# A change to a kernel

A Trainium2 kernel in raw Bass. Each change is traced through the code before it is run; then its result is given, and at the end why.

## The inputs

From the reference program:

~~~python
kernel_name = 'mk_audio_tower_d2_tok_audfeat512_r4_96edc5'
~~~

The reference program's inputs, by name, type and shape:

~~~text
x: float32 [32, 375, 64]
L0_tok_kernel: float32 [9, 64, 128]
L0_tok_bias: float32 [128]
L0_attn_We1: float32 [512, 128]
L0_attn_be1: float32 [512]
L0_attn_We2: float32 [128, 512]
L0_attn_be2: float32 [128]
L0_attn_Wk1: float32 [512, 128]
L0_attn_bk1: float32 [512]
L0_attn_Wk2: float32 [256, 512]
L0_attn_bk2: float32 [256]
L0_ffn_ln_g: float32 [128]
L0_ffn_ln_b: float32 [128]
L0_ffn_attn_w: float32 [128, 128]
L0_ffn_attn_b: float32 [128]
L0_ffn_gate_w: float32 [8, 128]
L0_ffn_fc1_w: float32 [8, 512, 128]
L0_ffn_fc1_b: float32 [8, 512]
L0_ffn_fc2_w: float32 [8, 128, 512]
L0_ffn_fc2_b: float32 [8, 128]
L0_ffn_next_w: float32 [128, 128]
L0_ffn_next_b: float32 [128]
L1_attn_qkv_w: float32 [384, 128]
L1_attn_qkv_b: float32 [384]
L1_attn_out_w: float32 [128, 128]
L1_attn_out_b: float32 [128]
L1_ffn_Wr: float32 [8, 128]
L1_ffn_br: float32 [8]
L1_ffn_W1: float32 [8, 128, 256]
L1_ffn_b1: float32 [8, 256]
L1_ffn_W2: float32 [8, 256, 128]
L1_ffn_b2: float32 [8, 128]
~~~

## The kernel

This version passes the check below. Parts that the changes do not touch are left out, as marked.

~~~python
from contextlib import ExitStack
import numpy as np
import concourse.bass as bass
from concourse import mybir
F32 = mybir.dt.float32
F32R = mybir.dt.float32r
I32 = mybir.dt.int32
ALU = mybir.AluOpType
ACT = mybir.ActivationFunctionType
AX = mybir.AxisListType
NB, L_IN, CIN = 32, 375, 64
TAPS = 9
L = L_IN - TAPS + 1
D = 128
CH, TP = 3, 124
NT = CH * TP
TLAST = L - 2 * TP
XW = NT + TAPS + 1
XPAD = XW + 2
NPAIR = (TAPS + 1) // 2
NH, HD = 8, 16
E0, H0 = 8, 512
E1, H1 = 8, 256
EPS_LN = 1e-5
EPS_TOK = 1e-7
W2_BANK = (2, 3, 3, 3, 2, 3, 2, 3)
LAM_HALF = 1.0 / (1.0 + 1e-7)
FACTOR = HD ** -0.5
WEIGHTS = [("conv", NPAIR * D), ("k2", 4 * 2 * D), ("e2", 4 * D), ("attn", D), ("next", D), ("v", D),
           ("out", D), ("router", D), ("b2", D), ("w2", E1 * 2 * D), ("ident", D), ("ones", D)]
SPLIT = [("k1", 512), ("e1", 512), ("qk", 8 * D), ("w1", E1 * H1)]
COLS = [("bk1", 4), ("be1", 4), ("bk2", 2), ("ln_g", 1), ("ln_b", 1), ("attn_b", 1), ("qkb", 8), ("b1", 16),
        ("qneg", 1), ("kneg", 1)]
ROWS = [("tok_b", D), ("be2", D), ("next_b", D), ("vb", D), ("out_b", D), ("br", E1), ("before", E1 * E1)]
FFW = H0 + H0 + 4 + 1
def offsets(parts):
    at, n = {}, 0
    for name, width in parts:
        at[name] = (n, n + width)
        n += width
    return at, n
W_AT, W_N = offsets(WEIGHTS)
S_AT, S_N = offsets(SPLIT)
C_AT, C_N = offsets(COLS)
R_AT, R_N = offsets(ROWS)
SCHEDULE = """
a.window b.norm1 b.turn1 a.split_fc1 b.qk0 b.qk1 a.conv b.qk2 a.tanh b.qk3 b.values a.norm1 b.s0 b.s1 a.turn1
b.s2 b.s3 a.hid0 b.s4 a.hid1 b.s5 b.s6 a.hid2 b.s7 b.s8 a.hid3 b.s9 a.queries b.s10 b.s11 a.keys b.maxT b.st0
a.emb b.st1 a.scores b.st2 b.st3 a.exp b.st4 b.st5 a.probsT b.av0 a.attend b.st6 b.st7 a.norm2 b.av1 b.ctx
a.turn2 b.ctxT a.attn b.proj b.turn2 a.fc1_0 b.router b.top2 a.fc1_1 b.first a.fc1_2 b.e0 b.e1 a.fc1_3 b.combT
b.e2 a.fc2 b.bias a.last b.e3 b.e4 a.gelu b.e5 b.e6 a.result b.e7
""".split()
class Signal:
    def __init__(self, sem, per):
        self.sem, self.per = sem, per
    def at(self, b, count):
        return b * self.per + count
    def through(self, b):
        return b * self.per + self.per
    def before(self, b):
        return b * self.per
def later(b):
    return not (isinstance(b, int) and b == 0)
def weave(a, b):
    streams = {"a": a, "b": b}
    ahead = {k: next(v) if v is not None else None for k, v in streams.items()}
    for step in SCHEDULE:
        while ahead[step[0]] == step:
            ahead[step[0]] = next(streams[step[0]], None)
    assert ahead == {"a": None, "b": None}, ahead
def tower_kernel(nc, x, weights, split_w, cols, rows, ffw, out):
    with ExitStack() as ctx:
        def sb(name, shape, dt=F32):
            return ctx.enter_context(nc.sbuf_tensor(name, shape, dt))
        def signal(name, per):
            return Signal(ctx.enter_context(nc.semaphore(name)), per)
        W = sb("W", [128, W_N])
        WH = sb("WH", [128, S_N], F32R)
        WL = sb("WL", [128, S_N], F32R)
        C = sb("C", [128, C_N])
        ROW = sb("ROW", [128, R_N])
        GATE = sb("GATE", [128, 16])
        MAGIC = sb("MAGIC", [128, 3], I32)
        def w(name, i=0, width=D):
            lo = W_AT[name][0] + i * width
            return W[:, lo:lo + width]
        def ws(name, i):
            lo = S_AT[name][0] + i * D
            return WH[:, lo:lo + D], WL[:, lo:lo + D]
        def col(name, i=0):
            return C[:, C_AT[name][0] + i:C_AT[name][0] + i + 1]
        def row(name):
            return ROW[0:TP, R_AT[name][0]:R_AT[name][1]]
        def row3(name):
            return row(name).unsqueeze(1).to_broadcast([TP, CH, R_AT[name][1] - R_AT[name][0]])
        ident = w("ident")
        identT = ident[0:TP, 0:TP]
        XX = sb("XX", [128, XW])
        SQ = sb("SQ", [128, XW])
        S4 = sb("S4", [128, XW])
        S8 = sb("S8", [128, XW])
        FW = sb("FW", [128, FFW])
        F1H = sb("F1H", [128, H0], F32R)
        F1L = sb("F1L", [128, H0], F32R)
        smA = sb("smA", [TP, 16, CH])
        stA = sb("stA", [TP, CH, 6])
        mvA = sb("mvA", [TP, CH, 2])
        TOK = sb("TOK", [TP, CH, D])
        HA = sb("HA", [TP, CH, D])
        NA = sb("NA", [TP, CH, D])
        NA2 = sb("NA2", [TP, CH, D])
        XHa = sb("XHa", [128, NT], F32R)
        XLa = sb("XLa", [128, NT], F32R)
        K1 = sb("K1", [128, 4, NT])
        E1t = sb("E1t", [128, 4, NT])
        KQH = sb("KQH", [128, 2, NT], F32R)
        KQL = sb("KQL", [128, 2, NT], F32R)
        EMB = sb("EMB", [TP, CH, D])
        EX = sb("EX", [TP, CH, NT])
        EXT = E1t[0:TP, 0:CH, :]
        XF = sb("XF", [128, NT])
        NTt = sb("NTt", [128, NT])
        XA = sb("XA", [128, NT])
        G0 = K1
        Y0 = sb("Y0", [128, NT])
        NX = sb("NX", [TP, CH, D])
        NG = sb("NG", [TP, CH, D])
        HN = sb("HN", [TP, CH, D])
        smB = sb("smB", [TP, 16, CH])
        stB = sb("stB", [TP, CH, 6])
        mvB = sb("mvB", [TP, CH, 2])
        NBt = sb("NBt", [TP, CH, D])
        XFb = sb("XFb", [128, NT])
        XHb = sb("XHb", [128, NT], F32R)
        XLb = sb("XLb", [128, NT], F32R)
        QKF = sb("QKF", [128, 4, NT])
        QKR = sb("QKR", [128, 4, NT], F32R)
        Q = sb("Q", [128, 4, NT], F32R)
        Q2 = sb("Q2", [128, 4, NT], F32R)
        KZ = sb("KZ", [128, NH, NT], F32R)
        V = sb("V", [TP, CH, NH, 32])
        MX = sb("MX", [TP, NH, CH])
        M = sb("M", [TP, CH, NH, 64])
        ET = sb("ET", [128, NH, CH, NT])
        WS = ET[:, :, :, :].rearrange("p h c t -> p (h c t)")[:, 0:S_N]
        CT = sb("CT", [128, 2, NT])
        RD = sb("RD", [TP, CH, NH])
        CN = sb("CN", [TP, CH, D])
        spare = ET[:, :, :, :].rearrange("p h c t -> p (h c t)")
        G1 = spare[:, 0:4 * NT].rearrange("p (j t) -> p j t", j=4)
        CNT = spare[:, 4 * NT:5 * NT]
        CBT = spare[:, 5 * NT:6 * NT]
        HB = sb("HB", [TP, CH, D])
        LG = sb("LG", [TP, CH, E1])
        PRB = sb("PRB", [TP, CH, E1])
        BEAT = sb("BEAT", [TP, CH, E1, E1])
        TIE = sb("TIE", [TP, CH, E1, E1])
        CNTB = sb("CNTB", [TP, CH, E1])
        CB = sb("CB", [TP, CH, D])
        PA = ctx.enter_context(nc.psum_tensor("PA", [128, 4, 512], F32))
        PB = ctx.enter_context(nc.psum_tensor("PB", [128, 4, 512], F32))
        def tm(bank, P):
            return P[0:TP, bank, 0:CH * D].rearrange("p (c d) -> p c d", c=CH)
        def chunk(tile, c, n=TP):
            return tile[:, c * TP:c * TP + n]
# ... lines 166 to 205 left out
        fc2_mm = signal("fc2_mm", 1)
        y0_out = signal("y0_out", 1)
        next_mm = signal("next_mm", 1)
        next_in = signal("next_in", 1)
        gelu_n = signal("gelu_n", 1)
        hn_ready = signal("hn_ready", 1)
        dveB = signal("dveB", 40)
        n3_ready = signal("n3_ready", 2)
        n3T_mm = signal("n3T_mm", 2)
        xb_hi = signal("xb_hi", 2)
        xb_lo = signal("xb_lo", 2)
        xb_full = signal("xb_full", 2)
        qk_mm = signal("qk_mm", 8)
# ... lines 219 to 233 left out
        ct_out = signal("ct_out", 2)
        ctT_mm = signal("ctT_mm", 2)
        cn_ready = signal("cn_ready", 1)
        cnT_mm = signal("cnT_mm", 1)
        cnT_out = signal("cnT_out", 1)
        out_mm = signal("out_mm", 1)
        hb_ready = signal("hb_ready", 1)
        rt_mm = signal("rt_mm", 1)
        rt_in = signal("rt_in", 1)
        rt_exp = signal("rt_exp", 1)
        cbT_mm = signal("cbT_mm", 1)
        cbT_out = signal("cbT_out", 1)
        b2_mm = signal("b2_mm", 1)
# ... lines 247 to 250 left out
        stored = signal("stored", 32)
        class Chain:
            def __init__(self, eng, sig, b):
                self.eng, self.sig, self.b, self.n = eng, sig, b, 0
            def __call__(self, ins):
                self.n += 1
                ins.then_inc(self.sig.sem, 1)
                self.eng.wait_ge(self.sig.sem, self.b * self.sig.per + self.n)
            def end(self):
                assert self.n == self.sig.per, (self.n, self.sig.per)
        def run_streams(eng, stream_a, stream_b):
            weave(stream_a(0), None)
            with eng.Fori(1, NB) as b:
                weave(stream_a(b), stream_b(b - 1))
            weave(None, stream_b(NB - 1))
        block = ctx.enter_context(nc.Block())
        @block.sync
        def _(sp):
            sp.dma_start(W[:, :], weights).then_inc(loaded.sem, 16)
            sp.dma_start(WS, split_w).then_inc(loaded.sem, 16)
            sp.dma_start(C[:, :], cols).then_inc(loaded.sem, 16)
            sp.dma_start(ROW[:, :], rows).then_inc(loaded.sem, 16)
            def load_x(b):
                if later(b):
                    sp.wait_ge(conv_done.sem, conv_done.before(b))
                    sp.wait_ge(window_sums.sem, window_sums.before(b))
                sp.dma_start(XX[0:CIN, :], x[b, :, 0:XW]).then_inc(x_loaded.sem, 16)
                sp.dma_start(XX[CIN:128, :], x[b, :, 1:XW + 1]).then_inc(x_loaded.sem, 16)
            def load_ffw(b):
                if later(b):
                    sp.wait_ge(y0_out.sem, y0_out.before(b))
                    sp.wait_ge(f1_split.sem, f1_split.before(b))
                sp.dma_start(FW[:, :], ffw[(b // 2) % E0]).then_inc(ffw_loaded.sem, 16)
            def store(b):
                sp.wait_ge(w2_out.sem, w2_out.through(b))
                sp.dma_start(out[b, 0:2 * TP, :].rearrange("(c p) d -> p c d", c=2),
                             HB[:, 0:2, :]).then_inc(stored.sem, 16)
                sp.dma_start(out[b, 2 * TP:L, :], HB[0:TLAST, 2, :]).then_inc(stored.sem, 16)
            load_x(0)
            load_ffw(0)
            load_x(1)
            load_ffw(1)
            with sp.Fori(1, NB - 1) as b:
                load_x(b + 1)
                load_ffw(b + 1)
                store(b - 1)
            store(NB - 2)
            store(NB - 1)
            sp.wait_ge(stored.sem, NB * stored.per)
        @block.gpsimd
        def _(g):
            def gate(i):
                g.tensor_tensor(GATE[:, i:i + 1], GATE[:, 15:16], GATE[:, 15:16], ALU.add)
            def pool_a(b):
                link = Chain(g, poolA, b)
                yield "a.window"
                g.wait_ge(x_loaded.sem, x_loaded.through(b))
                if later(b):
                    g.wait_ge(wsq_done.sem, wsq_done.before(b))
                link(g.tensor_tensor(SQ[:, :], XX[:, :], XX[:, :], ALU.mult))
                link(g.tensor_tensor(S4[:, 0:NT + 4], SQ[:, 0:NT + 4], SQ[:, 2:NT + 6], ALU.add))
                link(g.tensor_tensor(S8[:, 0:NT], S4[:, 0:NT], S4[:, 4:NT + 4], ALU.add))
                g.tensor_tensor(S8[0:CIN, 0:NT], S8[0:CIN, 0:NT], SQ[0:CIN, 8:NT + 8],
                                ALU.add).then_inc(window_sums.sem, 1)
                yield "a.split_fc1"
                g.wait_ge(ffw_loaded.sem, ffw_loaded.through(b))
                if later(b):
                    g.wait_ge(fc1_mm.sem, fc1_mm.before(b))
                gate(8)
                link(g.tensor_scalar(F1H[:, :], FW[:, 0:H0], 1.0, 0.0, ALU.mult, ALU.add))
                g.tensor_tensor(F1L[:, :], FW[:, 0:H0], F1H[:, :], ALU.subtract).then_inc(f1_split.sem, 1)
                link.end()
            def pool_b(b):
                for p in range(4):
                    yield f"b.qk{p}"
                    full, rounded = QKF[:, 2 * (p % 2):2 * (p % 2) + 2, :], QKR[:, 2 * (p % 2):2 * (p % 2) + 2, :]
                    g.wait_ge(qk_full.sem, qk_full.at(b, 2 * p + 2))
                    if p >= 2:
                        g.wait_ge(k_out.sem, k_out.at(b, p - 1))
                    elif later(b):
                        g.wait_ge(k_out.sem, k_out.before(b))
                    gate(2 * p)
                    g.tensor_scalar(rounded[:, 1, :], full[:, 1, :], 1.0, 0.0, ALU.mult,
                                    ALU.add).then_inc(qk_round.sem, 1)
                    g.tensor_scalar(rounded[:, 0, :], full[:, 0, :], 1.0, 0.0, ALU.mult,
                                    ALU.add).then_inc(qk_round.sem, 1)
                    g.wait_ge(qk_round.sem, qk_round.at(b, 2 * p + 2))
                    if later(b):
                        g.wait_ge(q2_out.sem, q2_out.before(b))
                    gate(2 * p + 1)
                    g.tensor_scalar(rounded[:, 0, :], rounded[:, 0, :], col("qneg"), 0.0, ALU.mult,
                                    ALU.add).then_inc(q_signed.sem, 1)
                    g.wait_ge(q_signed.sem, q_signed.at(b, p + 1))
                    g.tensor_tensor(Q[:, p, :], rounded[:, 0, :], full[:, 0, :], ALU.add).then_inc(q_out.sem, 1)
            g.memset(KZ[:, :, :].bitcast(F32), 0.0)
            g.memset(V[:, :, :, HD:32], 0.0)
            g.memset(M[:, :, :, :], 0.0)
            g.memset(CB[:, :, :], 0.0)
            g.memset(GATE[:, :], 0.0)
            g.memset(MAGIC[:, :], 0x5F3759DF).then_inc(zeros_set.sem, 1)
            g.wait_ge(zeros_set.sem, 1)
            g.memset(V[:, :, :, HD:HD + 1], 1.0).then_inc(zeros_set.sem, 1)
            g.wait_ge(loaded.sem, 64)
            run_streams(g, pool_a, pool_b)
        @block.tensor
        def _(pe):
            def mm3(o, wt, xt):
                pe.matmul(o, wt[0], xt[0], start=True, stop=False)
                pe.matmul(o, wt[0], xt[1], start=False, stop=False)
                return pe.matmul(o, wt[1], xt[0], start=False, stop=True)
            def keys(k):
                return TP if k < CH - 1 else TLAST
            def pe_a(b):
                yield "a.window"
                pe.wait_ge(window_sums.sem, window_sums.through(b))
                if later(b):
                    pe.wait_ge(next_in.sem, next_in.before(b))
                for c in range(CH):
                    mm = pe.matmul(tm(0, PA)[:, c, :], chunk(S8, c), w("ones"), start=True, stop=True)
# ... lines 370 to 372 left out
                if later(b):
                    pe.wait_ge(gelu0.sem, gelu0.before(b))
                for c in range(CH):
                    for j in range(NPAIR):
# ... lines 377 to 381 left out
                if later(b):
                    pe.wait_ge(xa_out.sem, xa_out.before(b))
                for c in range(CH):
                    mm = pe.transpose(chunk(PA[:, 2, :], c), NA[:, c, :], identT)
# ... lines 386 to 399 left out
                    mm3(PA[:, 3 - j % 2, 0:NT], ws("e1", j), (XHa[:, :], XLa[:, :])).then_inc(e1_mm.sem, 1)
# ... lines 401 to 442 left out
                pe.matmul(PA[:, 2, 0:NT], w("attn"), NTt[:, :], start=True, stop=True).then_inc(at_mm.sem, 1)
# ... lines 444 to 461 left out
            def pe_b(b):
# ... lines 463 to 506 left out
                def scores_t(h):
                    for k in range(CH):
                        if h == 0:
                            pe.wait_ge(q2_out.sem, q2_out.at(b, k + 1))
                        else:
                            pe.wait_ge(exp1.sem, exp1.at(b, CH * (h - 1) + k + 1))
                        pe.matmul(PB[0:keys(k), k, 0:NT], chunk(KZ[:, h, :], k, keys(k)), Q2[:, h // 2, :],
                                  start=True, stop=True).then_inc(st_mm.sem, 1)
                def attend(q):
                    pe.wait_ge(exp1.sem, exp1.at(b, 4 * CH * (q + 1)))
                    if q == 0:
                        pe.wait_ge(q2_out.sem, q2_out.through(b))
                    else:
                        pe.wait_ge(ct_out.sem, ct_out.at(b, 1))
                    for k in range(CH):
                        for j in range(4):
                            mm = pe.matmul(PB[32 * j:32 * j + 32, 3, 0:NT], V[0:keys(k), k, 4 * q + j, :],
                                           ET[0:keys(k), 4 * q + j, k, :], start=(k == 0), stop=(k == CH - 1),
                                           skip_group_check=True)
                    mm.then_inc(av1_mm.sem, 1)
# ... lines 527 to 544 left out
                mm.then_inc(cnT_mm.sem, 1)
                yield "b.proj"
                pe.wait_ge(cnT_out.sem, cnT_out.through(b))
                for c in range(CH):
                    mm = pe.matmul(tm(3, PB)[:, c, :], chunk(CNT, c), w("out"), start=True, stop=True)
                mm.then_inc(out_mm.sem, 1)
                yield "b.turn2"
                pe.wait_ge(n3_ready.sem, n3_ready.at(b, 2))
                for c in range(CH):
                    mm = pe.transpose(chunk(PB[:, 0, :], c), NBt[:, c, :], identT)
                mm.then_inc(n3T_mm.sem, 1)
                yield "b.router"
                pe.wait_ge(xb_hi.sem, xb_hi.at(b, 2))
                for c in range(CH):
                    mm = pe.matmul(tm(1, PB)[:, c, :], chunk(XFb, c), w("router"), start=True, stop=True)
                mm.then_inc(rt_mm.sem, 1)
                def w1(t):
                    if t == 1:
                        pe.wait_ge(rt_in.sem, rt_in.through(b))
                    if t >= 2:
                        pe.wait_ge(gelu1.sem, gelu1.at(b, t - 1))
                    mm3(PB[:, t % 2, 0:NT], ws("w1", t), (XHb[:, :], XLb[:, :])).then_inc(w1_mm.sem, 1)
                def w2(e):
                    pe.wait_ge(gelu1.sem, gelu1.at(b, 2 * e + 2))
                    if e >= 2:
                        pe.wait_ge(w2_out.sem, w2_out.at(b, e))
                    for c in range(CH):
                        for j in range(2):
                            mm = pe.matmul(tm(W2_BANK[e], PB)[:, c, :], chunk(G1[:, (2 * e + j) % 4, :], c),
                                           w("w2", 2 * e + j), start=(j == 0), stop=(j == 1))
                    mm.then_inc(w2_mm.sem, 1)
                yield "b.first"
                pe.wait_ge(xb_lo.sem, xb_lo.at(b, 2))
                w1(0)
                w1(1)
                for e in range(E1):
                    yield f"b.e{e}"
                    if e + 1 < E1:
                        w1(2 * e + 2)
                        w1(2 * e + 3)
                    w2(e)
                    if e == 1:
                        yield "b.combT"
                        pe.wait_ge(w2_out.sem, w2_out.at(b, 1))
                        for c in range(CH):
                            mm = pe.transpose(chunk(PB[:, 2, :], c), CB[:, c, :], identT)
                        mm.then_inc(cbT_mm.sem, 1)
                    if e == 2:
                        yield "b.bias"
                        pe.wait_ge(cbT_out.sem, cbT_out.through(b))
                        for c in range(CH):
                            mm = pe.matmul(tm(2, PB)[:, c, :], chunk(CBT, c), w("b2"), start=True, stop=True)
                        mm.then_inc(b2_mm.sem, 1)
            pe.wait_ge(loaded.sem, 64)
            pe.wait_ge(weights_split.sem, 2)
            run_streams(pe, pe_a, pe_b)
        @block.scalar
        def _(s):
            def act_a(b):
                yield "a.tanh"
                s.wait_ge(conv_done.sem, conv_done.through(b))
                s.wait_ge(tok_scale.sem, tok_scale.through(b))
                if later(b):
                    s.wait_ge(n1_ready.sem, n1_ready.before(b))
                for c in range(CH):
                    a = s.activation(TOK[:, c, :], tm(1, PA)[:, c, :], ACT.Tanh, scale=smA[:, 4, c:c + 1])
                a.then_inc(tanh_done.sem, 1)
                yield "a.turn1"
                s.wait_ge(n1T_done.sem, n1T_done.through(b))
                s.activation(XHa[:, :], PA[:, 2, 0:NT], ACT.Copy).then_inc(xa_hi.sem, 1)
                for j in range(4):
                    yield f"a.hid{j}"
                    s.wait_ge(k1_mm.sem, k1_mm.at(b, j + 1))
                    s.activation(K1[:, j, :], PA[:, j % 2, 0:NT], ACT.Relu, bias=col("bk1", j)).then_inc(k1_out.sem, 1)
                for n, (i, name) in enumerate(((1, "a.queries"), (0, "a.keys"))):
                    yield name
                    s.wait_ge(kq_mm.sem, kq_mm.at(b, n + 1))
                    s.activation(KQH[:, i, :], PA[:, i, 0:NT], ACT.Identity, bias=col("bk2", i)).then_inc(kq_hi.sem, 1)
                yield "a.exp"
                s.wait_ge(max0.sem, max0.through(b))
                for c in range(CH):
                    s.activation(EX[:, c, 0:L], PA[0:TP, c, 0:L], ACT.Exp, bias=smA[:, 5, c:c + 1],
                                 accum_out=smA[:, 6 + c, 0:1]).then_inc(exp0.sem, 1)
                yield "a.probsT"
                s.wait_ge(exT_mm.sem, exT_mm.at(b, 1))
                s.activation(EXT[:, 0, :], PA[0:TP, 0, 0:NT], ACT.Copy).then_inc(exT_out.sem, 1)
                s.wait_ge(exT_mm.sem, exT_mm.at(b, 3))
                s.activation(EXT[0:TLAST, 2, :], PA[0:TLAST, 2, 0:NT], ACT.Copy).then_inc(exT_out.sem, 1)
                yield "a.turn2"
                s.wait_ge(n2T_done.sem, n2T_done.at(b, 1))
                s.activation(XF[:, :], PA[:, 0, 0:NT], ACT.Copy).then_inc(xf_out.sem, 1)
                s.wait_ge(n2T_done.sem, n2T_done.at(b, 2))
                s.activation(NTt[:, :], PA[:, 1, 0:NT], ACT.Identity, bias=col("ln_b"), scale=col("ln_g"))\
                    .then_inc(nt_out.sem, 1)
                for j in range(4):
                    yield f"a.fc1_{j}"
                    s.wait_ge(fc1_mm.sem, fc1_mm.at(b, j + 1))
                    s.activation(G0[:, j, :], PA[:, (3 + j) % 4, 0:NT], ACT.Gelu,
                                 bias=FW[:, 2 * H0 + j:2 * H0 + j + 1]).then_inc(gelu0.sem, 1)
                yield "a.gelu"
                s.wait_ge(next_in.sem, next_in.through(b))
                s.activation(NG[:, :, :], NX[:, :, :], ACT.Gelu).then_inc(gelu_n.sem, 1)
            def act_b(b):
                yield "b.turn1"
                s.wait_ge(n3T_mm.sem, n3T_mm.at(b, 1))
                s.activation(XHb[:, :], PB[:, 0, 0:NT], ACT.Copy).then_inc(xb_hi.sem, 1)
                s.activation(XFb[:, :], PB[:, 0, 0:NT], ACT.Copy).then_inc(xb_full.sem, 1)
                for p in range(4):
                    yield f"b.qk{p}"
# ... lines 654 to 656 left out
                    elif later(b):
                        s.wait_ge(q_out.sem, q_out.before(b))
                        s.wait_ge(k_out.sem, k_out.before(b))
                    for i in (2 * p, 2 * p + 1):
                        s.wait_ge(qk_mm.sem, qk_mm.at(b, i + 1))
                        s.activation(QKF[:, i % 4, :], PB[:, 1 + i % 3, 0:NT], ACT.Identity,
                                     bias=col("qkb", i)).then_inc(qk_full.sem, 1)
                def exps(h):
                    if h == 0 and later(b):
                        s.wait_ge(w2_mm.sem, w2_mm.before(b))
                    for k in range(CH):
                        n = TP if k < CH - 1 else TLAST
                        s.wait_ge(st_mm.sem, st_mm.at(b, CH * h + k + 1))
                        s.activation(ET[0:n, h, k, :], PB[0:n, k, 0:NT], ACT.Exp, scale=FACTOR).then_inc(exp1.sem, 1)
                def context(q):
                    s.wait_ge(av1_mm.sem, av1_mm.at(b, q + 1))
                    s.activation(CT[:, q, :], PB[:, 3, 0:NT], ACT.Copy).then_inc(ct_out.sem, 1)
# ... lines 674 to 678 left out
                        context(0)
                yield "b.av1"
                context(1)
                yield "b.ctxT"
                s.wait_ge(cnT_mm.sem, cnT_mm.through(b))
                s.activation(CNT, PB[:, 2, 0:NT], ACT.Copy).then_inc(cnT_out.sem, 1)
                yield "b.turn2"
                s.wait_ge(n3T_mm.sem, n3T_mm.at(b, 2))
                s.activation(XFb[:, :], PB[:, 0, 0:NT], ACT.Copy).then_inc(xb_full.sem, 1)
                s.activation(XHb[:, :], PB[:, 0, 0:NT], ACT.Copy).then_inc(xb_hi.sem, 1)
                yield "b.router"
                s.wait_ge(rt_in.sem, rt_in.through(b))
                s.activation(PRB[:, :, :], LG[:, :, :], ACT.Exp).then_inc(rt_exp.sem, 1)
                def gelu(t):
                    s.wait_ge(w1_mm.sem, w1_mm.at(b, t + 1))
                    if t >= 4:
                        s.wait_ge(w2_mm.sem, w2_mm.at(b, t // 2 - 1))
                    s.activation(G1[:, t % 4, :], PB[:, t % 2, 0:NT], ACT.Gelu, bias=col("b1", t))\
                        .then_inc(gelu1.sem, 1)
                yield "b.first"
                gelu(0)
                gelu(1)
                for e in range(E1 - 1):
                    yield f"b.e{e}"
                    gelu(2 * e + 2)
                    gelu(2 * e + 3)
            s.wait_ge(loaded.sem, 64)
            run_streams(s, act_a, act_b)
        @block.vector
        def _(v):
            def rsqrt(y, x, small, at, link):
                half, t = small[:, at, :], small[:, at + 1, :]
                v.tensor_scalar(half, x, -0.5, None, ALU.mult)
                link(v.tensor_scalar(t.bitcast(I32), x.bitcast(I32), 1, None, ALU.logical_shift_right))
                link(v.tensor_tensor(y.bitcast(I32), MAGIC[0:TP, :], t.bitcast(I32), ALU.subtract))
                for _ in range(3):
                    link(v.tensor_tensor(t, y, y, ALU.mult))
                    link(v.tensor_tensor(t, t, half, ALU.mult))
                    link(v.scalar_tensor_tensor(out=y, in0=t, scalar=1.5, in1=y, op0=ALU.add, op1=ALU.mult))
            def norm_stats(h, st, mv, small, link):
                for c in range(CH):
                    last = v.bn_stats(st[:, c, :], h[:, c, :])
                link(last)
                v.tensor_tensor(small[:, 15, 0:1], small[:, 15, 2:3], small[:, 15, 2:3], ALU.add)
                for c in range(CH):
                    last = v.bn_aggr(mv[:, c, :], st[:, c, :])
                link(last)
                link(v.tensor_scalar(small[:, 1, :], mv[:, :, 1], EPS_LN, None, ALU.add))
                rsqrt(small[:, 0, :], small[:, 1, :], small, 2, link)
            def dve_a(b):
# ... lines 729 to 731 left out
                if later(b):
                    v.wait_ge(tanh_done.sem, tanh_done.before(b))
                link(v.tensor_scalar(smA[:, 1, :], tm(0, PA)[:, :, 0], 1e-30, None, ALU.max))
                rsqrt(smA[:, 0, :], smA[:, 1, :], smA, 2, link)
                link(v.tensor_tensor(smA[:, 0, :], smA[:, 0, :], smA[:, 1, :], ALU.mult))
                link(v.tensor_scalar(smA[:, 0, :], smA[:, 0, :], EPS_TOK, 1.0, ALU.add, ALU.max))
                link(v.reciprocal(smA[:, 1, :], smA[:, 0, :]))
                v.tensor_scalar(smA[:, 4, :], smA[:, 1, :], LAM_HALF, None, ALU.mult).then_inc(tok_scale.sem, 1)
                yield "a.norm1"
                v.wait_ge(tanh_done.sem, tanh_done.through(b))
# ... lines 742 to 783 left out
                for c in range(CH):
                    last = v.tensor_scalar(NA[:, c, :], HA[:, c, :], mvA[:, c, 0:1], smA[:, 0, c:c + 1],
                                           ALU.subtract, ALU.mult)
                last.then_inc(n2_ready.sem, 1)
                yield "a.norm2"
                link(v.tensor_tensor(smA[:, 1, :], smA[:, 0, :], smA[:, 0, :], ALU.mult))
# ... lines 790 to 793 left out
                for c in range(CH):
                    last = v.tensor_scalar(NA2[:, c, :], NA[:, c, :], smA[:, 10, c:c + 1], None, ALU.mult)
                last.then_inc(n2_ready.sem, 1)
                yield "a.attn"
                v.wait_ge(at_mm.sem, at_mm.through(b))
# ... lines 799 to 802 left out
                v.wait_ge(xa_out.sem, xa_out.at(b, 1))
                v.tensor_tensor(XLa[:, :], XA[:, :], XHa[:, :], ALU.subtract).then_inc(xa_out.sem, 1)
                yield "a.fc2"
                v.wait_ge(fc2_mm.sem, fc2_mm.through(b))
                v.tensor_scalar(Y0[:, :], PA[:, 3, 0:NT], FW[:, 2 * H0 + 4:2 * H0 + 5], None, ALU.add)\
                    .then_inc(y0_out.sem, 1)
                yield "a.last"
                v.wait_ge(next_mm.sem, next_mm.through(b))
                v.tensor_tensor(NX[:, :, :], tm(0, PA), row3("next_b"), ALU.add).then_inc(next_in.sem, 1)
                yield "a.result"
                v.wait_ge(gelu_n.sem, gelu_n.through(b))
                if later(b):
                    v.wait_ge(hb_ready.sem, hb_ready.before(b))
                v.tensor_tensor(HN[:, :, :], HA[:, :, :], NG[:, :, :], ALU.add).then_inc(hn_ready.sem, 1)
                link.end()
            def dve_b(b):
                link = Chain(v, dveB, b)
                def normalise(h):
                    norm_stats(h, stB, mvB, smB, link)
                    for c in range(CH):
                        last = v.tensor_scalar(NBt[:, c, :], h[:, c, :], mvB[:, c, 0:1], smB[:, 0, c:c + 1],
                                               ALU.subtract, ALU.mult)
                    last.then_inc(n3_ready.sem, 1)
                def input_lo(i):
                    v.wait_ge(xb_hi.sem, xb_hi.at(b, i))
                    v.wait_ge(xb_full.sem, xb_full.at(b, i))
                    v.tensor_tensor(XLb[:, :], PB[:, 0, 0:NT], XHb[:, :], ALU.subtract).then_inc(xb_lo.sem, 1)
                yield "b.norm1"
                v.wait_ge(hn_ready.sem, hn_ready.through(b))
                normalise(HN)
                yield "b.turn1"
                input_lo(1)
                for p in range(4):
                    yield f"b.qk{p}"
                    v.wait_ge(qk_round.sem, qk_round.at(b, 2 * p + 1))
                    for i in range(2):
                        r = slice(64 * i, 64 * i + 64)
                        last = v.scalar_tensor_tensor(out=KZ[r, 2 * p + i, :], in0=QKR[r, 2 * (p % 2) + 1, :],
                                                      scalar=col("kneg")[r, :], in1=QKF[r, 2 * (p % 2) + 1, :],
                                                      op0=ALU.mult, op1=ALU.add)
                    last.then_inc(k_out.sem, 1)
                yield "b.values"
                v.wait_ge(v_mm.sem, v_mm.through(b))
                v.tensor_tensor(V[:, :, :, 0:HD], tm(0, PB).rearrange("p c (h d) -> p c h d", h=NH),
                                row3("vb").rearrange("p c (h d) -> p c h d", h=NH), ALU.add).then_inc(v_out.sem, 1)
                for step in range(12):
                    yield f"b.s{step}"
# ... lines 850 to 865 left out
                link(last)
                for q in range(2):
                    last = v.tensor_tensor(
                        CN[:, :, 64 * q:64 * q + 64].rearrange("p c (h d) -> p c h d", h=4), ct[q][:, :, :, 0:HD],
                        RD[:, :, 4 * q:4 * q + 4].unsqueeze(3).to_broadcast([TP, CH, 4, HD]), ALU.mult)
                last.then_inc(cn_ready.sem, 1)
                yield "b.ctxT"
                if later(b):
                    v.wait_ge(stored.sem, stored.before(b))
                link(v.tensor_tensor(HB[:, :, :], HN[:, :, :], row3("out_b"), ALU.add))
                yield "b.proj"
                v.wait_ge(out_mm.sem, out_mm.through(b))
                v.tensor_tensor(HB[:, :, :], tm(3, PB), HB[:, :, :], ALU.add).then_inc(hb_ready.sem, 1)
                v.wait_ge(hb_ready.sem, hb_ready.through(b))
                normalise(HB)
                yield "b.router"
                v.wait_ge(rt_mm.sem, rt_mm.through(b))
                link(v.tensor_tensor(LG[:, :, :], tm(1, PB)[:, :, 0:E1], row3("br"), ALU.add))
                link(v.tensor_reduce(smB[:, 5, :], LG[:, :, :], AX.X, ALU.max))
                v.tensor_tensor(LG[:, :, :], LG[:, :, :], smB[:, 5, :].unsqueeze(2).to_broadcast([TP, CH, E1]),
                                ALU.subtract).then_inc(rt_in.sem, 1)
                input_lo(2)
                yield "b.top2"
                v.wait_ge(rt_exp.sem, rt_exp.through(b))
                link(v.tensor_reduce(smB[:, 6, :], PRB[:, :, :], AX.X, ALU.add))
                link(v.reciprocal(smB[:, 7, :], smB[:, 6, :]))
                link(v.tensor_tensor(PRB[:, :, :], PRB[:, :, :],
                                     smB[:, 7, :].unsqueeze(2).to_broadcast([TP, CH, E1]), ALU.mult))
                mine = PRB[:, :, :].unsqueeze(3).to_broadcast([TP, CH, E1, E1])
# ... lines 895 to 899 left out
                link(v.tensor_tensor(TIE[:, :, :, :], TIE[:, :, :, :], before, ALU.mult))
                link(v.tensor_tensor(BEAT[:, :, :, :], BEAT[:, :, :, :], TIE[:, :, :, :], ALU.add))
                link(v.tensor_reduce(CNTB[:, :, :], BEAT[:, :, :, :], AX.X, ALU.add))
                link(v.scalar_tensor_tensor(out=CB[:, :, 0:E1], in0=CNTB[:, :, :], scalar=1.5, in1=PRB[:, :, :],
                                            op0=ALU.is_lt, op1=ALU.mult))
                for e in range(E1):
                    yield f"b.e{e}"
                    v.wait_ge(w2_mm.sem, w2_mm.at(b, e + 1))
                    if e > 0:
                        v.wait_ge(w2_out.sem, w2_out.at(b, e if e < 3 else e + 1))
                    for c in range(CH):
                        last = v.scalar_tensor_tensor(out=HB[:, c, :], in0=tm(W2_BANK[e], PB)[:, c, :],
                                                      scalar=CB[:, c, e:e + 1], in1=HB[:, c, :],
                                                      op0=ALU.mult, op1=ALU.add)
                    last.then_inc(w2_out.sem, 1)
                    if e == 1:
                        yield "b.combT"
                        v.wait_ge(cbT_mm.sem, cbT_mm.through(b))
                        v.tensor_copy(CBT, PB[:, 2, 0:NT]).then_inc(cbT_out.sem, 1)
                    if e == 2:
                        yield "b.bias"
                        v.wait_ge(b2_mm.sem, b2_mm.through(b))
                        v.wait_ge(w2_out.sem, w2_out.at(b, 3))
                        v.tensor_tensor(HB[:, :, :], tm(2, PB), HB[:, :, :], ALU.add).then_inc(w2_out.sem, 1)
                link.end()
            v.wait_ge(loaded.sem, 64)
            v.wait_ge(zeros_set.sem, 2)
            v.memset(smA[:, 15, :], 0.0)
            v.memset(smB[:, 15, :], 0.0)
            v.tensor_copy(WH[:, :], WS).then_inc(weights_split.sem, 1)
            v.wait_ge(weights_split.sem, 1)
            v.tensor_tensor(WL[:, :], WS, WH[:, :], ALU.subtract).then_inc(weights_split.sem, 1)
            run_streams(v, dve_a, dve_b)
_INS = ["x", "weights", "split_w", "cols", "rows", "ffw"]
def lay_out(i):
    f = np.float32
    a = {k: np.asarray(v) for k, v in i.items()}
    def blocks(m):
        n = m.shape[0] // 128
        return m.reshape(n, 128, -1).transpose(1, 0, 2).reshape(128, -1)
    def wide(m):
        o = np.zeros((m.shape[0], 128), f)
        o[:, :m.shape[1]] = m
        return o
    x = np.zeros((NB, CIN, XPAD), f)
    x[:, :, :L_IN] = a["x"].transpose(0, 2, 1)
    conv = np.zeros((TAPS + 1, CIN, D), f)
# ... lines 947 to 977 left out
    before = np.tril(np.ones((E1, E1), f), -1)
# ... lines 979 to 995 left out
def kernel(**inputs):
# ... lines 997 to 1003 left out
    for name in _INS:
        value = arrays[f"in_{name}"]
        args.append(nc.dram_tensor(f"in_{name}", value.shape, mybir.dt.from_np(value.dtype), kind="ExternalInput").ap())
    out = nc.dram_tensor("out_0", (NB, L, D), F32, kind="ExternalOutput").ap()
# ... lines 1008 to 1011 left out
~~~

## The check

Each version is built for the chip and then run in the instruction-level simulator with its race detector on. The run must end, and the outputs must be finite and agree with the reference within bounds. A version can fail by a data race, a semaphore race, a deadlock, NaN or inf, wrong values, a read of memory that it has not written, or a refusal by the build. The simulator fills memory that was never written with NaN and refuses most reads of bytes that still belong to an earlier tile. The race detector takes semaphore waits and drains, with what follows from them, as order. Queue order serves between TensorE's matmuls and transposes, except in the row-tile case below; on another engine it does not order a compute instruction's write after an earlier compute instruction's read, whatever the distance. It also counts as data races, when nothing orders them, two engines on one PSUM bank and 32-partition quadrant, reads included; two matmuls from different row tiles of one tiling mode into one bank and quadrant; and two Pool instructions in which different Q7 cores both read or both write the same 16 partitions, the cores being counted from each operand's start partition. A wait on an engine's compute instruction covers its earlier compute instructions. Most reads of SBUF or PSUM bytes last written under another tensor's name are refused, padding included.

## Change 1, to the kernel above

~~~diff
--- before.py
+++ after.py
@@ -44,11 +44,11 @@
 C_AT, C_N = offsets(COLS)
 R_AT, R_N = offsets(ROWS)
 SCHEDULE = """
-a.window b.norm1 b.turn1 a.split_fc1 b.qk0 b.qk1 a.conv b.qk2 a.tanh b.qk3 b.values a.norm1 b.s0 b.s1 a.turn1
-b.s2 b.s3 a.hid0 b.s4 a.hid1 b.s5 b.s6 a.hid2 b.s7 b.s8 a.hid3 b.s9 a.queries b.s10 b.s11 a.keys b.maxT b.st0
-a.emb b.st1 a.scores b.st2 b.st3 a.exp b.st4 b.st5 a.probsT b.av0 a.attend b.st6 b.st7 a.norm2 b.av1 b.ctx
-a.turn2 b.ctxT a.attn b.proj b.turn2 a.fc1_0 b.router b.top2 a.fc1_1 b.first a.fc1_2 b.e0 b.e1 a.fc1_3 b.combT
-b.e2 a.fc2 b.bias a.last b.e3 b.e4 a.gelu b.e5 b.e6 a.result b.e7
+a.window c.turn2 c.router a.split_fc1 c.top2 c.first a.conv c.e0 a.tanh c.e1 c.combT a.norm1 c.e2 c.bias
+a.turn1 c.e3 a.hid0 c.e4 c.e5 a.hid1 c.e6 c.e7 a.hid2 b.norm1 a.hid3 b.turn1 b.qk0 a.queries b.qk1 b.qk2
+a.keys b.qk3 a.emb b.values b.s0 a.scores b.s1 b.s2 a.exp b.s3 b.s4 a.probsT b.s5 a.attend b.s6 b.s7 a.norm2
+b.s8 b.s9 a.turn2 b.s10 a.attn b.s11 b.maxT a.fc1_0 b.st0 b.st1 a.fc1_1 b.st2 a.fc1_2 b.st3 b.st4 a.fc1_3
+b.st5 b.av0 a.fc2 b.st6 a.last b.st7 b.av1 a.gelu b.ctx b.ctxT a.result b.proj
 """.split()
 class Signal:
     def __init__(self, sem, per):
@@ -61,13 +61,15 @@
         return b * self.per
 def later(b):
     return not (isinstance(b, int) and b == 0)
-def weave(a, b):
-    streams = {"a": a, "b": b}
-    ahead = {k: next(v) if v is not None else None for k, v in streams.items()}
+def weave(a=None, b=None, c=None):
+    streams = {"a": a, "b": b, "c": c}
+    ahead = {k: next(v, None) if v is not None else None for k, v in streams.items()}
     for step in SCHEDULE:
         while ahead[step[0]] == step:
             ahead[step[0]] = next(streams[step[0]], None)
-    assert ahead == {"a": None, "b": None}, ahead
+    assert set(ahead.values()) == {None}, ahead
+def nothing(b):
+    yield from ()
 def tower_kernel(nc, x, weights, split_w, cols, rows, ffw, out):
     with ExitStack() as ctx:
         def sb(name, shape, dt=F32):
@@ -209,7 +211,8 @@
         next_in = signal("next_in", 1)
         gelu_n = signal("gelu_n", 1)
         hn_ready = signal("hn_ready", 1)
-        dveB = signal("dveB", 40)
+        dveB = signal("dveB", 30)
+        dveC = signal("dveC", 10)
         n3_ready = signal("n3_ready", 2)
         n3T_mm = signal("n3T_mm", 2)
         xb_hi = signal("xb_hi", 2)
@@ -258,11 +261,13 @@
                 self.eng.wait_ge(self.sig.sem, self.b * self.sig.per + self.n)
             def end(self):
                 assert self.n == self.sig.per, (self.n, self.sig.per)
-        def run_streams(eng, stream_a, stream_b):
-            weave(stream_a(0), None)
-            with eng.Fori(1, NB) as b:
-                weave(stream_a(b), stream_b(b - 1))
-            weave(None, stream_b(NB - 1))
+        def run_streams(eng, stream_a, stream_b, stream_c):
+            weave(stream_a(0))
+            weave(stream_a(1), stream_b(0))
+            with eng.Fori(2, NB) as b:
+                weave(stream_a(b), stream_b(b - 1), stream_c(b - 2))
+            weave(None, stream_b(NB - 1), stream_c(NB - 2))
+            weave(None, None, stream_c(NB - 1))
         block = ctx.enter_context(nc.Block())
         @block.sync
         def _(sp):
@@ -290,10 +295,13 @@
             load_ffw(0)
             load_x(1)
             load_ffw(1)
-            with sp.Fori(1, NB - 1) as b:
+            load_x(2)
+            load_ffw(2)
+            with sp.Fori(2, NB - 1) as b:
                 load_x(b + 1)
+                store(b - 2)
                 load_ffw(b + 1)
-                store(b - 1)
+            store(NB - 3)
             store(NB - 2)
             store(NB - 1)
             sp.wait_ge(stored.sem, NB * stored.per)
@@ -351,7 +359,7 @@
             g.wait_ge(zeros_set.sem, 1)
             g.memset(V[:, :, :, HD:HD + 1], 1.0).then_inc(zeros_set.sem, 1)
             g.wait_ge(loaded.sem, 64)
-            run_streams(g, pool_a, pool_b)
+            run_streams(g, pool_a, pool_b, nothing)
         @block.tensor
         def _(pe):
             def mm3(o, wt, xt):
@@ -548,12 +556,13 @@
                 for c in range(CH):
                     mm = pe.matmul(tm(3, PB)[:, c, :], chunk(CNT, c), w("out"), start=True, stop=True)
                 mm.then_inc(out_mm.sem, 1)
-                yield "b.turn2"
+            def pe_c(b):
+                yield "c.turn2"
                 pe.wait_ge(n3_ready.sem, n3_ready.at(b, 2))
                 for c in range(CH):
                     mm = pe.transpose(chunk(PB[:, 0, :], c), NBt[:, c, :], identT)
                 mm.then_inc(n3T_mm.sem, 1)
-                yield "b.router"
+                yield "c.router"
                 pe.wait_ge(xb_hi.sem, xb_hi.at(b, 2))
                 for c in range(CH):
                     mm = pe.matmul(tm(1, PB)[:, c, :], chunk(XFb, c), w("router"), start=True, stop=True)
@@ -573,31 +582,31 @@
                             mm = pe.matmul(tm(W2_BANK[e], PB)[:, c, :], chunk(G1[:, (2 * e + j) % 4, :], c),
                                            w("w2", 2 * e + j), start=(j == 0), stop=(j == 1))
                     mm.then_inc(w2_mm.sem, 1)
-                yield "b.first"
+                yield "c.first"
                 pe.wait_ge(xb_lo.sem, xb_lo.at(b, 2))
                 w1(0)
                 w1(1)
                 for e in range(E1):
-                    yield f"b.e{e}"
+                    yield f"c.e{e}"
                     if e + 1 < E1:
                         w1(2 * e + 2)
                         w1(2 * e + 3)
                     w2(e)
                     if e == 1:
-                        yield "b.combT"
+                        yield "c.combT"
                         pe.wait_ge(w2_out.sem, w2_out.at(b, 1))
                         for c in range(CH):
                             mm = pe.transpose(chunk(PB[:, 2, :], c), CB[:, c, :], identT)
                         mm.then_inc(cbT_mm.sem, 1)
                     if e == 2:
-                        yield "b.bias"
+                        yield "c.bias"
                         pe.wait_ge(cbT_out.sem, cbT_out.through(b))
                         for c in range(CH):
                             mm = pe.matmul(tm(2, PB)[:, c, :], chunk(CBT, c), w("b2"), start=True, stop=True)
                         mm.then_inc(b2_mm.sem, 1)
             pe.wait_ge(loaded.sem, 64)
             pe.wait_ge(weights_split.sem, 2)
-            run_streams(pe, pe_a, pe_b)
+            run_streams(pe, pe_a, pe_b, pe_c)
         @block.scalar
         def _(s):
             def act_a(b):
@@ -682,11 +691,12 @@
                 yield "b.ctxT"
                 s.wait_ge(cnT_mm.sem, cnT_mm.through(b))
                 s.activation(CNT, PB[:, 2, 0:NT], ACT.Copy).then_inc(cnT_out.sem, 1)
-                yield "b.turn2"
+            def act_c(b):
+                yield "c.turn2"
                 s.wait_ge(n3T_mm.sem, n3T_mm.at(b, 2))
                 s.activation(XFb[:, :], PB[:, 0, 0:NT], ACT.Copy).then_inc(xb_full.sem, 1)
                 s.activation(XHb[:, :], PB[:, 0, 0:NT], ACT.Copy).then_inc(xb_hi.sem, 1)
-                yield "b.router"
+                yield "c.router"
                 s.wait_ge(rt_in.sem, rt_in.through(b))
                 s.activation(PRB[:, :, :], LG[:, :, :], ACT.Exp).then_inc(rt_exp.sem, 1)
                 def gelu(t):
@@ -695,15 +705,15 @@
                         s.wait_ge(w2_mm.sem, w2_mm.at(b, t // 2 - 1))
                     s.activation(G1[:, t % 4, :], PB[:, t % 2, 0:NT], ACT.Gelu, bias=col("b1", t))\
                         .then_inc(gelu1.sem, 1)
-                yield "b.first"
+                yield "c.first"
                 gelu(0)
                 gelu(1)
                 for e in range(E1 - 1):
-                    yield f"b.e{e}"
+                    yield f"c.e{e}"
                     gelu(2 * e + 2)
                     gelu(2 * e + 3)
             s.wait_ge(loaded.sem, 64)
-            run_streams(s, act_a, act_b)
+            run_streams(s, act_a, act_b, act_c)
         @block.vector
         def _(v):
             def rsqrt(y, x, small, at, link):
@@ -823,15 +833,15 @@
                         last = v.tensor_scalar(NBt[:, c, :], h[:, c, :], mvB[:, c, 0:1], smB[:, 0, c:c + 1],
                                                ALU.subtract, ALU.mult)
                     last.then_inc(n3_ready.sem, 1)
-                def input_lo(i):
-                    v.wait_ge(xb_hi.sem, xb_hi.at(b, i))
-                    v.wait_ge(xb_full.sem, xb_full.at(b, i))
-                    v.tensor_tensor(XLb[:, :], PB[:, 0, 0:NT], XHb[:, :], ALU.subtract).then_inc(xb_lo.sem, 1)
                 yield "b.norm1"
                 v.wait_ge(hn_ready.sem, hn_ready.through(b))
+                if later(b):
+                    v.wait_ge(n3T_mm.sem, n3T_mm.before(b))
                 normalise(HN)
                 yield "b.turn1"
-                input_lo(1)
+                v.wait_ge(xb_full.sem, xb_full.at(b, 1))
+                v.wait_ge(xb_hi.sem, xb_hi.at(b, 1))
+                v.tensor_tensor(XLb[:, :], PB[:, 0, 0:NT], XHb[:, :], ALU.subtract).then_inc(xb_lo.sem, 1)
                 for p in range(4):
                     yield f"b.qk{p}"
                     v.wait_ge(qk_round.sem, qk_round.at(b, 2 * p + 1))
@@ -878,14 +888,19 @@
                 v.tensor_tensor(HB[:, :, :], tm(3, PB), HB[:, :, :], ALU.add).then_inc(hb_ready.sem, 1)
                 v.wait_ge(hb_ready.sem, hb_ready.through(b))
                 normalise(HB)
-                yield "b.router"
+                link.end()
+            def dve_c(b):
+                link = Chain(v, dveC, b)
+                yield "c.router"
                 v.wait_ge(rt_mm.sem, rt_mm.through(b))
                 link(v.tensor_tensor(LG[:, :, :], tm(1, PB)[:, :, 0:E1], row3("br"), ALU.add))
                 link(v.tensor_reduce(smB[:, 5, :], LG[:, :, :], AX.X, ALU.max))
                 v.tensor_tensor(LG[:, :, :], LG[:, :, :], smB[:, 5, :].unsqueeze(2).to_broadcast([TP, CH, E1]),
                                 ALU.subtract).then_inc(rt_in.sem, 1)
-                input_lo(2)
-                yield "b.top2"
+                v.wait_ge(xb_full.sem, xb_full.at(b, 2))
+                v.wait_ge(xb_hi.sem, xb_hi.at(b, 2))
+                v.tensor_tensor(XLb[:, :], PB[:, 0, 0:NT], XHb[:, :], ALU.subtract).then_inc(xb_lo.sem, 1)
+                yield "c.top2"
                 v.wait_ge(rt_exp.sem, rt_exp.through(b))
                 link(v.tensor_reduce(smB[:, 6, :], PRB[:, :, :], AX.X, ALU.add))
                 link(v.reciprocal(smB[:, 7, :], smB[:, 6, :]))
@@ -903,7 +918,7 @@
                 link(v.scalar_tensor_tensor(out=CB[:, :, 0:E1], in0=CNTB[:, :, :], scalar=1.5, in1=PRB[:, :, :],
                                             op0=ALU.is_lt, op1=ALU.mult))
                 for e in range(E1):
-                    yield f"b.e{e}"
+                    yield f"c.e{e}"
                     v.wait_ge(w2_mm.sem, w2_mm.at(b, e + 1))
                     if e > 0:
                         v.wait_ge(w2_out.sem, w2_out.at(b, e if e < 3 else e + 1))
@@ -913,11 +928,11 @@
                                                       op0=ALU.mult, op1=ALU.add)
                     last.then_inc(w2_out.sem, 1)
                     if e == 1:
-                        yield "b.combT"
+                        yield "c.combT"
                         v.wait_ge(cbT_mm.sem, cbT_mm.through(b))
                         v.tensor_copy(CBT, PB[:, 2, 0:NT]).then_inc(cbT_out.sem, 1)
                     if e == 2:
-                        yield "b.bias"
+                        yield "c.bias"
                         v.wait_ge(b2_mm.sem, b2_mm.through(b))
                         v.wait_ge(w2_out.sem, w2_out.at(b, 3))
                         v.tensor_tensor(HB[:, :, :], tm(2, PB), HB[:, :, :], ALU.add).then_inc(w2_out.sem, 1)
@@ -929,7 +944,7 @@
             v.tensor_copy(WH[:, :], WS).then_inc(weights_split.sem, 1)
             v.wait_ge(weights_split.sem, 1)
             v.tensor_tensor(WL[:, :], WS, WH[:, :], ALU.subtract).then_inc(weights_split.sem, 1)
-            run_streams(v, dve_a, dve_b)
+            run_streams(v, dve_a, dve_b, dve_c)
 _INS = ["x", "weights", "split_w", "cols", "rows", "ffw"]
 def lay_out(i):
     f = np.float32
~~~

### Trace

1. Hunks in order.
- SCHEDULE: a third letter `c`. The steps turn2 to e7 move from `b` to `c` and are placed early. `b.norm1` now follows `c.e7`, and the list ends `b.ctx b.ctxT a.result b.proj`.
- `weave` takes three streams, uses `next(v, None)` and asserts that all are exhausted; `nothing` is an empty generator.
- `dveB` goes from 40 to 30, and a new `dveC` has 10.
- `run_streams`: a(0); a(1) with b(0); a loop from 2 to NB with a(b), b(b-1), c(b-2); then b(31) with c(30); then c(31).
- SP: load_x(2) and load_ffw(2) are hoisted, the loop runs from 2, the store is of b-2 and sits before load_ffw, and a `store(NB - 3)` tail is added.
- Pool passes `nothing`.
- PE: `pe_c` takes turn2, router, w1, w2, combT and bias (PB banks 0 to 3, G1, CBT, CB).
- ACT: `act_c` takes turn2, router and the gelus.
- DVE: `input_lo` is inlined twice with its two waits swapped; `b.norm1` gains a wait on `n3T_mm`; `dve_b` ends after the second normalise; `dve_c` starts at the router.

2. Weave mechanics. For each step, `while ahead[step[0]] == step` calls next(), which runs the code after that yield up to the next yield. So the code under a name is issued at that name's place in SCHEDULE. `nothing` gives None at once. Printed c names on PE: turn2, router, first, e0, e1, combT, e2, bias, e3 to e7, and the list has them in that order. On DVE: router, top2, e0, e1, combT, e2, bias, e3 to e7. On ACT: turn2, router, first, e0 to e6. The b names keep their order: norm1, turn1, qk0 to qk3, values, s0 to s11, maxT, st0 to st5, av0, st6, st7, av1, ctx, ctxT, proj. The assertion holds for the printed names.

3. Chain counts. norm_stats links bn_stats, bn_aggr and one tensor_scalar, then rsqrt links 2 + 9, which makes 14. Two normalises are 28. `link(last)` before CN and the HB add give 30, matching dveB. The router has 2, top2 prints 3, then TIE, BEAT, CNTB and CB are 4, which makes 9. The old total of 40 leaves exactly one link in unprinted lines (850-865 or 895-899), and dveC = 10 needs it in the latter. Those lines are left out; nothing printed contradicts it.

4. Order inside b and c. In iteration i the engines run c(i-2) before b(i-1), and c(i-1) comes in iteration i+1. Does any b/c pair swap? The sequence b(0), c(0), b(1), c(1) is the old b stream cut in two, so PB banks, G1/CNT/CBT inside ET, xb_hi, xb_lo and n3T_mm counts run in the old order. For instance n3T_mm: b(0).turn1 makes 1, c(0).turn2 makes 2, b(1).turn1 makes 3. For NBt, norm1 of b = 1 waits `n3T_mm.before(1)` = 2, which c(0).turn2 supplies earlier on PE. ET: `exps` at h == 0 waits `w2_mm.before(b)`, met by c(b-1) earlier in the same iteration. No pair swaps.

5. `later` on loop expressions. c(b-2) begins at value 0 with a non-integer expression, but `dve_c`, `act_c` and `pe_c` print no `later`. b(b-1) begins at 1, and b(0) is given as an int. This closes.

6. SP. load_x(2) waits conv_done and window_sums of a(1); load_ffw(2) waits `y0_out.before(2)` = 2, from a(1).fc2. Loop trip 2: load_x(3) needs a(2).conv, then store(0) needs w2_out through c(0) in engine iteration 2, then load_ffw(3) needs a(2).fc2. b(1).ctxT waits `stored.before(1)` = 32, from store(0). A middle trip has the same form. Last trip 30: load_x(31), store(28), load_ffw(31), then the stores of 29, 30 and 31. b(30).ctxT waits for store(29), which stands behind load_ffw(31), which needs y0 of 30 from the previous engine iteration. SP itself closes no cycle.

7. What a and b share: HN. DVE writes it in `a.result` and reads it in `b.norm1` and in `b.ctxT` (`link(v.tensor_tensor(HB[:, :, :], HN[:, :, :], row3("out_b"), ALU.add))`). The guard in `a.result` is unchanged: `if later(b): v.wait_ge(hb_ready.sem, hb_ready.before(b))`. hb_ready has per 1, so a(b) waits for b increments, meaning the projections of b(0) to b(b-1).

8. Where does that increment stand now? It is in dve_b under `yield "b.proj"`: `v.tensor_tensor(HB[:, :, :], tm(3, PB), HB[:, :, :], ALU.add).then_inc(hb_ready.sem, 1)`. The old list had `b.proj` well before `a.result`. The new list ends `b.ctxT a.result b.proj`. So DVE is given a.result before b.proj.

9. First trips by hand. weave(a(0)): b is the int 0, `later` is false, and a.result needs no hb_ready. weave(a(1), b(0)): `later(1)` is true, so a(1).result waits hb_ready >= 1. Increments so far: none, since b(0).proj is the first. It comes after the wait in DVE's own program. The Trainium skill describes each engine as one instruction stream with its own program counter, and VectorE's queue as strict FIFO, so a wait that DVE has reached keeps its later instructions from running. DVE waits for its own later add.

10. Can another increment lift it to 1? The only printed `.then_inc(hb_ready.sem, ...)` is that one, and per = 1 fits one per trip. The unprinted parts of dve_b (850-865) lie between the s steps and ctx, before HB is formed. No printed line increments it elsewhere. The wait also names the right count, so no earlier trip's increment is available.

11. The rest of the machine then. PE finishes b(0).proj (out_mm) and goes on to iteration 2: a(2).window, then c(0).turn2, waiting on `n3_ready.at(0, 2)`, whose second increment comes from the normalise in b.proj on DVE. Pool and ACT stop similarly. SP holds at store(0), waiting w2_out. Nothing is able to move DVE.

12. Earlier candidates. Before this point only a(0) and most of a(1) with b(0) run. The two streams use PA and PB separately, with their own small tiles and Chain semaphores. The swapped waits in the lo subtract wait for the same two counts. `b.norm1` of b(0) adds no wait. No printed line shows a race or an operand that the build must refuse; Fori(2, NB) and the new semaphore are plain.

13. Weighing. The wait on hb_ready in a(1).result is met on no schedule, because consumer and producer are on one engine in the wrong order. The uncertain link count of step 3 is smaller and consistent. The forecast is a hang in the prologue pass that joins a(1) with b(0).

Verdict before the run: it deadlocks (chance of passing: 3 in 100).

### Result

The version deadlocked.

~~~text
DeadlockException: Deadlock detected!
simulate(): machine quiescent with 43 timeline(s) still parked — deadlock:
  core 0 I-2166: parked on SemWait { wait: SyncWait { sync_type: semaphore, id: 149, ant_name: Some("n3T_mm"), wait_mode: sem_ge_reg, wait_value: None, wait_reg: Some("Activation_tmp_2163") }, receive_overhead_ns: 8 }
  core 0 I-255: parked on SemWait { wait: SyncWait { sync_type: semaphore, id: 154, ant_name: Some("qk_full"), wait_mode: sem_ge_reg, wait_value: None, wait_reg: Some("Pool_tmp_251") }, receive_overhead_ns: 8 }
  core 0 I-3167: parked on SemWait { wait: SyncWait { sync_type: semaphore, id: 175, ant_name: Some("hb_ready"), wait_mode: sem_ge_imm, wait_value: Some(1), wait_reg: None }, receive_overhead_ns: 7 }
[cut]
~~~

## Trying a fix

Step 9 found this fault. I-3167, parked on `hb_ready` with immediate 1, is its `a.result` wait for a(1); the register waits on `n3T_mm` and `qk_full` are ACT and Pool held up behind it, as in step 11. The rest is cut. `b.proj` has to precede `a.result`.

~~~diff
--- before.py
+++ after.py
@@ -49,5 +49,5 @@
 a.keys b.qk3 a.emb b.values b.s0 a.scores b.s1 b.s2 a.exp b.s3 b.s4 a.probsT b.s5 a.attend b.s6 b.s7 a.norm2
 b.s8 b.s9 a.turn2 b.s10 a.attn b.s11 b.maxT a.fc1_0 b.st0 b.st1 a.fc1_1 b.st2 a.fc1_2 b.st3 b.st4 a.fc1_3
-b.st5 b.av0 a.fc2 b.st6 a.last b.st7 b.av1 a.gelu b.ctx b.ctxT a.result b.proj
+b.st5 b.av0 a.fc2 b.st6 a.last b.st7 b.av1 a.gelu b.ctx b.ctxT b.proj a.result
 """.split()
 class Signal:
~~~

With the swap, the projection of b(b-1) raises `hb_ready` to b before `a.result` of a(b) waits for it, so HN stays guarded. `b.proj` needs only `out_mm`, which PE and ACT supply without `a.result`. Both Chain totals add up, and each stream keeps its own order. The store waits close through the last trip. The remaining risk is a hidden race in left-out lines that leaned on the old interleaving. Chance of passing: 88 in 100.

The patched version passed the check.

The run confirms that moving `b.proj` ahead of `a.result` cures the deadlock (not run on a chip). The risk named in the left-out lines did not show. The patch gives up issuing `a.result` ahead of the projection and the second normalise. No other printed place needs mending.

## Why change 1 failed

A wait is met only by an increment that is issued before it, when both stand on one engine. The order comes from the code: SCHEDULE fixes the vector engine's own program. The Trainium skill gives each engine one stream and names unsatisfiable waits as a cause of hangs, so a chip would hang too (not run). Before change 1 the list had `b.proj` well before `a.result`, which protected the same lines.

The trace in hindsight. Steps 8 to 10 decided it: `a.result` stands before `b.proj`, and the increment sits in `b.proj` alone among the printed lines. The message confirms the count of 1.

Step 11 is false in "SP holds at store(0), waiting w2_out". In trip 2 SP meets load_x(3) first, which waits `conv_done.before(3)`. The tensor engine likely stops at c(0).turn2, and the list puts `a.conv` after it, so SP likely stops at load_x(3) and never reaches store(0).

Recounted and right: 14 links per normalise, 30 for `dveB`, 9 printed for `dveC`. The tenth rests on left-out lines, as step 3 says. The old `link.end()` after the expert loop is untouched by the diff and now closes `dve_c`, so it asserts the 10. The version of change 1 and the patched one were both built with that assertion. Step 10 rested partly on left-out lines too, and the parked wait bears it out.

To carry over. When a new issue list moves one stream's step past another's on the same engine, check each kept cross-stream wait. Where the increments that it counts come from that same engine, they must still be issued earlier there; where they come from another engine, the waits must close no cycle. Trace this first in the prologue pass, where the count starts at 0.
